# A change to a kernel

A Trainium2 kernel in Tile for eight cores. Each change is traced through the code before it is run; then its result is given, and at the end why.

## The inputs

From the reference program:

~~~python
kernel_name = 'mk_seq_preln_d1_jaxref_r4_5b733f'
~~~

The reference program's inputs, by name, type and shape, before any split over the cores:

~~~text
L0_attn_x: bfloat16 [1, 4096, 256]
L0_attn_w_qkv: bfloat16 [256, 768]
L0_attn_w_out: bfloat16 [256, 256]
L0_ffn_Wg: bfloat16 [8, 256, 256]
L0_ffn_Wu: bfloat16 [8, 256, 256]
L0_ffn_Wd: bfloat16 [8, 256, 256]
L0_ffn_Wr: bfloat16 [256, 8]
L0_ffn_temperature: bfloat16 [1]
~~~

## The kernel

This version passes the check below.

~~~python
import math
import numpy as np
import ml_dtypes
from concourse import bass, mybir
from concourse.libnrt import PhysicalAddress, get_fabric, logical_to_physical_core_id
A = mybir.AluOpType
F = mybir.ActivationFunctionType
X = mybir.AxisListType.X
BF = mybir.dt.bfloat16
F32 = mybir.dt.float32
POOL = mybir.EngineType.Pool
SP = mybir.EngineType.SP
NCORE = 8
TOK = 512
NT = 4
D = 256
H = 16
HD = 16
NE = 8
LOWER = 0.5 - math.log(4.0 / 3.0)
UPPER = 0.5
CENTER = 1.0 / math.e
M = HD + 1
def input_shard_spec():
    return {"L0_attn_x": (None, ("core_a", "core_b", "hbm"), None)}
def _tables():
    half = HD // 2
    inv = (1.0 / 10000.0 ** (np.arange(half, dtype=np.float32) / half)).astype(np.float32)
    fr = np.arange(NCORE * TOK, dtype=np.float32)[:, None] * inv[None, :]
    scale = float(HD ** (-0.25))
    cos = np.cos(fr) * scale
    sin = np.sin(fr) * scale
    cs = np.concatenate([cos, cos, -sin, sin], axis=1)
    cs = cs.reshape(NCORE, NT, 128, 32).transpose(0, 2, 1, 3).reshape(NCORE, 128, NT * 32)
    sel = np.zeros((NCORE, 128, NCORE), np.float32)
    for r in range(NCORE):
        sel[r, :, :r] = 1.0
    percore = np.concatenate([cs, sel], axis=2).astype(ml_dtypes.bfloat16)
    p = np.arange(128)
    ident = np.eye(128)
    caus = (p[:, None] <= p[None, :]) * 1.0
    block = (p[:, None] // HD == np.arange(8 * M)[None, :] // M) * 1.0
    neg = np.where(p[:, None] > p[None, :], -1e30, 0.0)
    cst = np.concatenate([ident, caus, neg, block], axis=1).astype(ml_dtypes.bfloat16)
    par = np.stack([(p // 16) % 2 == 0, (p // 16) % 2 == 1], axis=1)
    tri = np.broadcast_to((np.arange(8)[None, :] < np.arange(8)[:, None]).reshape(1, 64), (128, 64))
    f32c = np.concatenate([par, tri], axis=1).astype(np.float32)
    return percore, cst, f32c
def _zip(*gens):
    gens = [[g, n] for g, n in gens]
    while gens:
        for item in list(gens):
            for _ in range(item[1]):
                try:
                    next(item[0])
                except StopIteration:
                    gens.remove(item)
                    break
def _run(g):
    for _ in g:
        pass
def kernel(tc, ins, outs):
    nc = tc.nc
    V, S, P, T = nc.vector, nc.scalar, nc.gpsimd, nc.tensor
    x_d, out_d = ins["L0_attn_x"], outs[0]
    percore, cst_np, f32_np = _tables()
    t_pc = nc.inline_tensor(percore, name="t_percore")
    t_cst = nc.inline_tensor(cst_np, name="t_cst")
    t_f32 = nc.inline_tensor(f32_np, name="t_f32")
    wsc = nc.dram_tensor("wsc", [2, NE, 256], BF)
    G8 = [list(range(8))]
    with (
        tc.sbuf_pool(name="sb", bufs=1) as sb,
        tc.sbuf_pool(name="wk", bufs=3) as wk,
        tc.psum_pool(name="mm", bufs=6) as mm,
        tc.psum_pool(name="ac", bufs=2) as ac,
    ):
        xs = sb.tile([128, NT, D], BF, name="xs")
        x_v = x_d[0].rearrange("(c p) d -> p c d", p=128)
        for h in range(2):
            nc.sync.dma_start(out=xs[:, 2 * h : 2 * h + 2], in_=x_v[:, 2 * h : 2 * h + 2])
        cst = sb.tile([128, 3 * 128 + 8 * M], BF, name="cst")
        nc.scalar.dma_start(out=cst[:], in_=t_cst[:, :])
        wqkv = sb.tile([128, 2, 768], BF, name="wqkv")
        nc.scalar.dma_start(out=wqkv[:], in_=ins["L0_attn_w_qkv"].rearrange("(k p) f -> p k f", p=128))
        S.preload_act_table_set("natural_log_exp_and_others")
        pid = nc.scalar.partition_id()
        pc = sb.tile([128, NT * 32 + 8], BF, name="pc")
        nc.scalar.dma_start(out=pc[:], in_=t_pc[bass.ds(pid, 1)].rearrange("o p f -> p (o f)"))
        f32c = sb.tile([128, 66], F32, name="f32c")
        nc.sync.dma_start(out=f32c[:], in_=t_f32[:, :])
        wout = sb.tile([128, 2, D], BF, name="wout")
        nc.sync.dma_start(out=wout[:], in_=ins["L0_attn_w_out"].rearrange("(k p) f -> p k f", p=128))
        wr = sb.tile([128, 2, NE], BF, name="wr")
        nc.sync.dma_start(out=wr[:], in_=ins["L0_ffn_Wr"].rearrange("(k p) f -> p k f", p=128))
        tmp_d = ins["L0_ffn_temperature"]
        temp = sb.tile([128, 1], BF, name="temp")
        nc.sync.dma_start(out=temp[:], in_=tmp_d[:].unsqueeze(0).broadcast_to([128, 1]))
        wg = sb.tile([128, NE, 2, 256], BF, name="wg")
        wu = sb.tile([128, NE, 2, 256], BF, name="wu")
        wd = sb.tile([128, NE, 2, 256], BF, name="wd")
        for t, n, s in ((wg, "L0_ffn_Wg", 0), (wu, "L0_ffn_Wu", 0), (wg, "L0_ffn_Wg", 4), (wu, "L0_ffn_Wu", 4)):
            for e in range(s, s + 4, 2):
                nc.sync.dma_start(out=t[:, e : e + 2], in_=ins[n][e : e + 2].rearrange("e (k p) f -> p e k f", p=128))
        for e in range(0, NE, 2):
            nc.sync.dma_start(
                out=wd[:, e : e + 2], in_=ins["L0_ffn_Wd"][e : e + 2].rearrange("e (k p) f -> p e k f", p=128)
            )
        ident = cst[:, 0:128]
        caus = cst[:, 128:256]
        neg = cst[:, 256:384]
        block = cst[:, 384 : 384 + 8 * M]
        par = f32c[:, 0:2]
        tri = f32c[:, 2:66]
        sel = pc[:, NT * 32 : NT * 32 + 8]
        pcv = pc[:, 0 : NT * 32].rearrange("p (c f) -> p c f", f=32)
        wz = sb.tile([128, 512], BF, name="wz")
        V.memset(wz[:], 0.0)
        def warmup(bank, n):
            for _ in range(n):
                T.matmul(bank, wz[:, 0:128], wz[:], start=True, stop=True, skip_group_check=True)
        vext = sb.tile([128, NT, H, M], BF, name="vext")
        V.memset(vext[:], 1.0)
        mhalf = sb.tile([128, 2], F32, name="mhalf")
        V.memset(mhalf[:], -0.5)
        cb = sb.tile([128, 1], F32, name="cb")
        V.memset(cb[:], 0.5 - CENTER)
        eps = sb.tile([128, 1], F32, name="eps")
        V.memset(eps[:], 1e-5)
        xnT = sb.tile([128, 2, TOK], BF, name="xnT")
        kf = sb.tile([128, NT, 256], BF, name="kf")
        qT = sb.tile([128, 2, TOK], BF, name="qT")
        kTm = sb.tile([128, 2, 2, TOK], BF, name="kTm")
        kvl = sb.tile([128, NT, 2, 8 * M], BF, name="kvl")
        tot = sb.tile([128, 2, 8 * M], F32, name="tot")
        cmp_ = sb.tile([128, 2 * M], BF, name="cmp")
        every = sb.tile([128, 8, 2 * M], BF, name="every")
        kvg = sb.tile([128, 2, 8 * M], BF, name="kvg")
        attnT = sb.tile([128, 2, TOK], BF, name="attnT")
        x2 = sb.tile([128, NT, D], F32, name="x2")
        xn2T = sb.tile([128, 2, TOK], BF, name="xn2T")
        lg = sb.tile([128, NT, NE], F32, name="lg")
        hs = sb.tile([128, NE, 2, TOK], BF, name="hs")
        xo = sb.tile([128, NT, D], BF, name="xo")
        wbc = sb.tile([128, 2, NE, 256], BF, name="wbc")
        gath = sb.tile([128, NT, NCORE, D], BF, name="gath")
        rt_ = sb.tile([128, 1], F32, name="rtmp")
        def hsl(h):
            return slice(h * 256, (h + 1) * 256)
        def csl(c):
            return slice(c * 128, (c + 1) * 128)
        mv1 = sb.tile([128, NT, 2], F32, name="mv1")
        rs1 = sb.tile([128, NT], F32, name="rs1")
        def ln1_stats(c):
            st = wk.tile([128, 6], F32, name="st", bufs=4)
            V.bn_stats(out=st[:], in_=xs[:, c])
            return st
        def ln1_aggr(c, st):
            V.bn_aggr(out=mv1[:, c], in_=st[:])
        def ln1_rstd(h):
            hc = slice(2 * h, 2 * h + 2)
            S.activation(out=rs1[:, hc], in_=mv1[:, hc, 1], func=F.Ln, bias=eps[:])
            S.activation(out=rs1[:, hc], in_=rs1[:, hc], func=F.Exp, scale=-0.5)
        def ln1_norm(c):
            xn = wk.tile([128, D], BF, name="xn", bufs=4)
            V.tensor_scalar(
                out=xn[:], in0=xs[:, c], scalar1=mv1[:, c, 0:1], scalar2=rs1[:, c : c + 1],
                op0=A.subtract, op1=A.mult,
            )
            return xn
        def xt(h, xns):
            tp = mm.tile([128, 2, 2, 128], BF, name="tp", tag="mm")
            for i in range(2):
                for k in range(2):
                    T.transpose(tp[:, k, i], xns[i][:, k * 128 : (k + 1) * 128], ident)
            return tp
        def xt_evac(h, tp, copy):
            copy(out=xnT[:, :, hsl(h)], in_=tp[:].rearrange("p k c t -> p k (c t)"))
        def proj(h, col, name, pool=mm, tag="mm"):
            ps = pool.tile([128, 2, 256], F32, name=name, tag=tag)
            for i in range(2):
                for k in range(2):
                    T.matmul(
                        ps[:, i], xnT[:, k, csl(2 * h + i)], wqkv[:, k, col : col + 256],
                        start=(i == 0 and k == 0), stop=k == 1, skip_group_check=True,
                    )
            return ps
        def raw_evac(ps, nm, split=False):
            raw = wk.tile([128, 2, 256], BF, name="raw" + nm)
            if split:
                S.copy(raw[:, 0], ps[:, 0])
                S.copy(raw[:, 1], ps[:, 1])
            else:
                S.copy(raw[:], ps[:])
            return raw
        def rope_m1(raw, h, nm, eng, split=False):
            m1 = wk.tile([128, 2, 256], BF, name="m1" + nm)
            for cs in ((slice(0, 1), slice(1, 2)) if split else (slice(0, 2),)):
                n = cs.stop - cs.start
                eng.tensor_tensor(
                    out=m1[:, cs].rearrange("p c (h j) -> p c h j", j=16),
                    in0=raw[:, cs].rearrange("p c (h j) -> p c h j", j=16),
                    in1=pcv[:, 2 * h + cs.start : 2 * h + cs.stop, 0:16].unsqueeze(2).broadcast_to([128, n, 16, 16]),
                    op=A.mult,
                )
            return m1
        def rope_m2(raw, h, nm, eng):
            m2 = wk.tile([128, 2, 256], BF, name="m2" + nm)
            for i in range(2):
                eng.tensor_tensor(
                    out=m2[:, i].rearrange("p (h s j) -> p h s j", s=2, j=8),
                    in0=raw[:, i].rearrange("p (h s j) -> p h s j", s=2, j=8)[:, :, ::-1, :],
                    in1=pcv[:, 2 * h + i, 16:32]
                    .rearrange("p (s j) -> p s j", s=2)
                    .unsqueeze(1)
                    .broadcast_to([128, 16, 2, 8]),
                    op=A.mult,
                )
            return m2
        def rope_add(m1, m2, nm):
            xr = wk.tile([128, 2, 256], BF, name="xr" + nm)
            V.tensor_tensor(out=xr[:], in0=m1[:], in1=m2[:], op=A.add)
            return xr
        def rope_exp(xr, nm):
            ex = wk.tile([128, 2, 256], BF, name="ex" + nm)
            S.activation(out=ex[:], in_=xr[:], func=F.Exp)
            return ex
        def elu_p1(xr):
            p1 = wk.tile([128, 2, 256], BF, name="p1", bufs=4)
            V.tensor_scalar(out=p1[:], in0=xr[:], scalar1=1.0, scalar2=None, op0=A.add)
            return p1
        def elu_min(ex):
            V.tensor_scalar(out=ex[:], in0=ex[:], scalar1=1.0, scalar2=None, op0=A.min)
        def elu_max(p1, ex, dst):
            V.tensor_tensor(out=dst, in0=p1[:], in1=ex[:], op=A.max)
        def vevac(ps, h):
            S.copy(vext[:, 2 * h : 2 * h + 2, :, 0:16], ps[:].rearrange("p c (h m) -> p c h m", m=16))
        blk2 = block.unsqueeze(1).broadcast_to([128, 2, 8 * M])
        def state(c, kvs, last):
            for hf in range(2):
                T.matmul(
                    kvs[:, hf], kf[:, c, hf * 128 : (hf + 1) * 128],
                    vext[:, c, hf * 8 : hf * 8 + 8].rearrange("p h m -> p (h m)"),
                    start=(c == 0 and hf == 0), stop=c == last, skip_group_check=True,
                )
        def prefix(c, kvs):
            V.tensor_tensor(out=kvl[:, c], in0=kvs[:], in1=blk2, op=A.mult)
        def compact():
            with nc.allow_low_precision(reason="one non-zero term per sum"):
                V.tensor_reduce(
                    out=cmp_[:].rearrange("p (a m) -> p a m", m=M),
                    in_=tot[:].rearrange("p a (h m) -> p a m h", m=M),
                    axis=X,
                    op=A.add,
                )
        selid = sb.tile([128, NCORE, 128], BF, name="selid")
        def recv_init():
            P.tensor_tensor(
                out=selid[:],
                in0=ident.unsqueeze(1).broadcast_to([128, NCORE, 128]),
                in1=sel.unsqueeze(2).broadcast_to([128, NCORE, 128]),
                op=A.mult,
            )
        def recv_sum(bank):
            for r in range(NCORE):
                T.matmul(
                    bank[:, 0 : 2 * M], selid[:, r], every[:, r],
                    start=r == 0, stop=r == NCORE - 1, skip_group_check=True,
                )
        def recv_expand(bank):
            V.tensor_tensor(
                out=kvg[:].rearrange("p a (h m) -> p a h m", m=M),
                in0=bank[:, 0 : 2 * M].rearrange("p (a m) -> p a m", m=M).unsqueeze(2).broadcast_to([128, 2, 8, M]),
                in1=block.rearrange("p (h m) -> p h m", m=M).unsqueeze(1).broadcast_to([128, 2, 8, M]),
                op=A.mult,
            )
        def q_rope_t(ms, qps, first):
            for k in range(2):
                for i in range(2):
                    T.matmul(
                        qps[:, k, csl(i)], ms[:, i, k * 128 : (k + 1) * 128], ident,
                        start=(first and k == 0 and i == 0), stop=not first, skip_group_check=True,
                    )
        def q_exp(qps):
            ex = wk.tile([128, 2, 256], BF, name="exq")
            S.activation(out=ex[:], in_=qps[:], func=F.Exp)
            return ex
        def q_max(h, qps, ex):
            V.scalar_tensor_tensor(
                out=qT[:, :, hsl(h)], in0=qps[:], scalar=1.0, in1=ex[:], op0=A.add, op1=A.max
            )
        def kt_mask(h, kraw):
            for e in range(2):
                P.tensor_scalar(
                    out=kTm[:, e, :, hsl(h)], in0=kraw[:], scalar1=par[:, e : e + 1], scalar2=None, op0=A.mult
                )
        def tr4(src, h, nm, tp=None):
            if tp is None:
                tp = mm.tile([128, 2, 2, 128], BF, name=nm, tag="mm")
            for k in range(2):
                for i in range(2):
                    T.transpose(tp[:, k, i], src[:, 2 * h + i, k * 128 : (k + 1) * 128], ident)
            return tp[:].rearrange("p k c t -> p k (c t)")
        def kt_evac(h, tp, e):
            S.activation(out=kTm[:, e, :, hsl(h)], in_=tp, func=F.Copy, scale=par[:, e : e + 1])
        def sbank():
            at = wk.tile([128, 4, 4, 128], BF, name="at", bufs=3)
            return at, []
        def sneg(sm, n, neg_too):
            n4 = neg.unsqueeze(1).broadcast_to([128, 4, 128])
            for _ in range(n):
                sp = mm.tile([128, 4, 128], F32, name="sp", tag="mm")
                if neg_too:
                    T.matmul(sp[:], ident, n4, start=True, stop=False, skip_group_check=True)
                sm[1].append(sp)
        def smul(c, sm, nact):
            sps = sm[1]
            for hf in range(2):
                for e in range(2):
                    for j in range(4):
                        pr = slice(32 * j, 32 * j + 32)
                        T.matmul(
                            sps[j][:, hf * 2 + e], kTm[pr, e, hf, csl(c)], qT[pr, hf, csl(c)],
                            start=(j >= nact and hf == 0 and e == 0), stop=(hf == 1 and e == 1), skip_group_check=True,
                        )
        def smat(c, nact):
            sm = sbank()
            sneg(sm, nact, True)
            sneg(sm, 4 - nact, False)
            smul(c, sm, nact)
            return sm
        def vmask(sm, j):
            V.tensor_tensor(
                out=sm[0][:, j], in0=sm[1][j][:], in1=caus.unsqueeze(1).broadcast_to([128, 4, 128]), op=A.mult
            )
        def amask(sm, j):
            S.activation(out=sm[0][:, j], in_=sm[1][j][:], func=F.Relu)
        def avmat(c, at, js, first, last=False):
            for n, j in enumerate(js):
                for hf in range(2):
                    for e in range(2):
                        h = hf * 8 + j * 2 + e
                        T.matmul(
                            avs[c][:, h], at[:, j, hf * 2 + e], vext[:, c, h],
                            start=first, stop=last and n == len(js) - 1 and hf == 1 and e == 1, skip_group_check=True,
                        )
                        first = False
        def inter(c, av, kv, last=False):
            for hf in range(2):
                T.matmul(
                    av[:, hf * 8 : hf * 8 + 8].rearrange("p h m -> p (h m)"), qT[:, hf, csl(c)], kv[:, hf],
                    start=False, stop=last, skip_group_check=True,
                )
        def norm_max(c):
            dn = wk.tile([128, H], F32, name="dn")
            V.tensor_scalar(out=dn[:], in0=avs[c][:, :, 16], scalar1=1e-6, scalar2=None, op0=A.max)
            return dn
        def norm_rec(dn):
            V.reciprocal(out=dn[:], in_=dn[:])
        def norm_mul(c, dn):
            a = wk.tile([128, H, HD], BF, name="attn")
            V.tensor_tensor(
                out=a[:], in0=avs[c][:, :, 0:16], in1=dn[:].unsqueeze(2).broadcast_to([128, H, HD]), op=A.mult
            )
            return a[:].rearrange("p h m -> p (h m)")
        avs = [None] * NT
        def av_all(c, sm):
            avs[c] = ac.tile([128, H, M], F32, name="av", tag="ac")
            avmat(c, sm[0], (0, 3), True)
            inter(c, avs[c], kvl[:, c])
            inter(c, avs[c], kvg)
            avmat(c, sm[0], (1, 2), False, True)
        def att_tr(c, a, pool=ac, tag="ac"):
            tp = pool.tile([128, 2, 128], BF, name="tpa", tag=tag)
            for k in range(2):
                T.transpose(tp[:, k], a[:, k * 128 : (k + 1) * 128], ident)
            return tp
        def att_ev(c, tp):
            S.copy(attnT[:, :, csl(c)], tp[:])
        def att_t(c, a):
            att_ev(c, att_tr(c, a, mm, "mm"))
        def oproj(c, pool=mm, tag="mm"):
            po = pool.tile([128, D], F32, name="po", tag=tag)
            T.matmul(po[:], ident, xs[:, c], start=True, stop=False)
            for hf in range(2):
                T.matmul(po[:], attnT[:, hf, csl(c)], wout[:, hf], start=False, stop=hf == 1)
            return po
        mv2 = sb.tile([128, NT, 2], F32, name="mv2")
        rs2 = sb.tile([128, NT], F32, name="rs2")
        nm2 = sb.tile([128, NT], F32, name="nm2")
        def resid(c, po):
            S.copy(x2[:, c], po[:])
        rsa = [sb.tile([128, 1], F32, name=f"rsa{c}") for c in range(2)]
        def ln2_stat(c, po):
            st = wk.tile([128, 6], F32, name="st2")
            V.bn_stats(out=st[:], in_=po[:])
            V.bn_aggr(out=mv2[:, c], in_=st[:])
        def ln2_rstd_one(c):
            lv = wk.tile([128, 1], F32, name="lv")
            S.activation(out=lv[:], in_=mv2[:, c, 1:2], func=F.Ln, bias=eps[:])
            S.activation(out=rsa[c][:], in_=lv[:], func=F.Exp, scale=-0.5)
        def ln2_stats(cs, pos):
            sts = []
            for po in pos:
                st = wk.tile([128, 6], F32, name="st2")
                V.bn_stats(out=st[:], in_=po[:])
                sts.append(st)
            for c, st in zip(cs, sts):
                V.bn_aggr(out=mv2[:, c], in_=st[:])
            return slice(cs[0], cs[-1] + 1)
        def ln2_rstd_act(sl):
            S.activation(out=rs2[:, sl], in_=mv2[:, sl, 1], func=F.Ln, bias=eps[:])
            S.activation(out=rs2[:, sl], in_=rs2[:, sl], func=F.Exp, scale=-0.5)
        def ln2_rstd_pool(sl):
            V.tensor_scalar(out=rs2[:, sl], in0=mv2[:, sl, 1], scalar1=1e-5, scalar2=None, op0=A.add)
            P.tensor_tensor(out=rs2[:, sl], in0=rs2[:, sl], in1=mhalf[:], op=A.pow)
        def ln2(c, po):
            xn2 = wk.tile([128, D], BF, name="xn2", bufs=4)
            V.tensor_scalar(
                out=xn2[:], in0=po[:], scalar1=mv2[:, c, 0:1], scalar2=rsa[c][:],
                op0=A.subtract, op1=A.mult,
            )
            return xn2
        def ln2_bias(sl):
            V.scalar_tensor_tensor(
                out=nm2[:, sl], in0=mv2[:, sl, 0], scalar=-1.0, in1=rs2[:, sl], op0=A.mult, op1=A.mult
            )
        def ln2_act(c, po):
            xn2 = wk.tile([128, D], BF, name="xn2", bufs=4)
            S.activation(
                out=xn2[:], in_=po[:], func=F.Identity, scale=rs2[:, c : c + 1], bias=nm2[:, c : c + 1]
            )
            return xn2
        def ln2_t(c, xn2, tp):
            for k in range(2):
                T.transpose(tp[:, k, c % 2], xn2[:, k * 128 : (k + 1) * 128], ident)
        def ln2_evac(h, tp):
            S.copy(xn2T[:, :, hsl(h)], tp[:].rearrange("p k c t -> p k (c t)"))
        def logits(h, pool, tag):
            pl = pool.tile([128, 2, NE], F32, name="pl", tag=tag)
            for i in range(2):
                for k in range(2):
                    T.matmul(
                        pl[:, i], xn2T[:, k, csl(2 * h + i)], wr[:, k],
                        start=(i == 0 and k == 0), stop=k == 1, skip_group_check=True,
                    )
            return pl
        def logits_evac(h, pl):
            V.tensor_scalar(
                out=lg[:, 2 * h : 2 * h + 2], in0=pl[:], scalar1=rt_[:], scalar2=0.5, op0=A.mult, op1=A.mult
            )
        def gu_mm(h, e, mid=None):
            g = mm.tile([128, 2, 256], F32, name="g", tag="mm")
            u = mm.tile([128, 2, 256], F32, name="u", tag="mm")
            for t, w in ((g, wg), (u, wu)):
                for i in range(2):
                    for k in range(2):
                        T.matmul(
                            t[:, i], w[:, e, k, i * 128 : (i + 1) * 128], xn2T[:, k, hsl(h)],
                            start=(i == 0 and k == 0), stop=k == 1, skip_group_check=True,
                        )
                if t is g and mid is not None:
                    mid()
            return g, u
        def gu_silu(u):
            h, e, pool, g, up = u
            sg = wk.tile([128, 2, 256], BF, name="sg")
            S.activation(out=sg[:], in_=g[:], func=F.Silu)
            u.append(sg)
        def gu_ucopy(u):
            us = wk.tile([128, 2, 256], BF, name="us")
            S.copy(us[:], u[4][:])
            u[4] = us
        def gu_mul(u):
            h, e, pool, g, up, sg = u
            (P if pool else V).tensor_tensor(out=hs[:, e, :, hsl(h)], in0=up[:], in1=sg[:], op=A.mult)
        def wmul(h, e, eng):
            eng.tensor_tensor(
                out=hs[:, e, :, hsl(h)], in0=hs[:, e, :, hsl(h)],
                in1=wbc[:, h, e].unsqueeze(1).broadcast_to([128, 2, 256]), op=A.mult,
            )
        def router(h):
            def rt(name, dt=F32):
                return sb.tile([128, 2, NE], dt, name=f"{name}{h}")
            inh, d1, w0, zz, th, rk = (rt(n) for n in ("inh", "d1", "w0", "zz", "th", "rk"))
            wb = rt("wb", BF)
            t = sb.tile([128, 2, 2, NE], F32, name=f"t{h}")
            u = sb.tile([128, 2, 2, NE], F32, name=f"u{h}")
            pw = sb.tile([128, 2, NE, NE], F32, name=f"pw{h}")
            pe = sb.tile([128, 2, NE, NE], F32, name=f"pe{h}")
            s1 = sb.tile([128, 2], F32, name=f"s1{h}")
            s2 = sb.tile([128, 2], F32, name=f"s2{h}")
            dj = d1[:].unsqueeze(2).broadcast_to([128, 2, NE, NE])
            de = d1[:].unsqueeze(3).broadcast_to([128, 2, NE, NE])
            trib = tri.rearrange("p (e j) -> p e j", j=8).unsqueeze(1).broadcast_to([128, 2, NE, NE])
            S.activation(out=th[:], in_=lg[:, 2 * h : 2 * h + 2], func=F.Tanh)
            S.activation(out=d1[:], in_=th[:], func=F.Abs, scale=0.5, bias=cb[:])
            S.activation(out=t[:, 0], in_=d1[:], func=F.Tanh, scale=-5.0)
            S.activation(out=t[:, 1], in_=d1[:], func=F.Tanh, scale=-0.5 / 0.3)
            yield
            V.tensor_scalar(out=inh[:], in0=th[:], scalar1=0.5, scalar2=0.5, op0=A.mult, op1=A.add)
            yield
            V.tensor_tensor(out=pe[:], in0=dj, in1=de, op=A.is_equal)
            P.tensor_tensor(out=pe[:], in0=pe[:], in1=trib, op=A.mult)
            yield
            V.tensor_scalar(out=u[:], in0=t[:], scalar1=-1.0, scalar2=1.0, op0=A.mult, op1=A.add)
            yield
            V.tensor_tensor(out=pw[:], in0=dj, in1=de, op=A.is_lt)
            P.tensor_tensor(out=pw[:], in0=pw[:], in1=pe[:], op=A.add)
            yield
            V.reciprocal(out=u[:], in_=u[:])
            yield
            V.tensor_scalar(out=zz[:], in0=inh[:], scalar1=LOWER, scalar2=None, op0=A.is_ge)
            yield
            V.scalar_tensor_tensor(out=t[:], in0=t[:], scalar=1.0, in1=u[:], op0=A.add, op1=A.mult)
            yield
            V.scalar_tensor_tensor(out=zz[:], in0=inh[:], scalar=UPPER, in1=zz[:], op0=A.is_le, op1=A.mult)
            yield
            V.tensor_tensor(out=w0[:], in0=t[:, 0], in1=zz[:], op=A.mult)
            yield
            V.tensor_reduce(out=rk[:], in_=pw[:], axis=X, op=A.add)
            yield
            V.tensor_reduce(out=s1[:], in_=w0[:], axis=X, op=A.add)
            yield
            V.scalar_tensor_tensor(out=rk[:], in0=rk[:], scalar=1.5, in1=t[:, 1], op0=A.is_lt, op1=A.mult)
            yield
            V.tensor_scalar(out=s1[:], in0=s1[:], scalar1=1e-8, scalar2=None, op0=A.is_lt)
            yield
            V.tensor_tensor(out=rk[:], in0=rk[:], in1=s1[:].unsqueeze(2).broadcast_to([128, 2, NE]), op=A.mult)
            yield
            V.tensor_tensor(out=w0[:], in0=w0[:], in1=rk[:], op=A.add)
            yield
            V.tensor_reduce(out=s2[:], in_=w0[:], axis=X, op=A.add)
            yield
            V.tensor_scalar(out=s2[:], in0=s2[:], scalar1=1e-8, scalar2=None, op0=A.max)
            yield
            V.reciprocal(out=s2[:], in_=s2[:])
            yield
            V.tensor_tensor(out=wb[:], in0=w0[:], in1=s2[:].unsqueeze(2).broadcast_to([128, 2, NE]), op=A.mult)
            wbs[h] = wb
        wbs = [None, None]
        def weights(h, wb):
            tpw = ac.tile([NE, 2, 128], BF, name="tpw", tag="ac")
            wT = sb.tile([NE, 256], BF, name=f"wT{h}")
            for c in range(2):
                T.transpose(tpw[:, c], wb[:, c], ident)
            S.copy(wT[:], tpw[:].rearrange("e c t -> e (c t)"))
            nc.sync.dma_start(out=wsc[h], in_=wT[:])
            nc.sync.dma_start(out=wbc[:, h], in_=wsc[h].unsqueeze(0).broadcast_to([128, NE, 256]))
        def down_mm(c, pool, tag):
            y = pool.tile([128, D], F32, name="yo", tag=tag)
            for e in range(NE):
                for i in range(2):
                    T.matmul(
                        y[:], hs[:, e, i, csl(c)], wd[:, e, i],
                        start=(e == 0 and i == 0), stop=(e == NE - 1 and i == 1), skip_group_check=True,
                    )
            return y
        def down_ev(c, y):
            V.tensor_tensor(out=xo[:, c], in0=y[:], in1=x2[:, c], op=A.add)
        def send_out(cc, c):
            ov = out_d[0].rearrange("(r c p) d -> p c r d", p=128, c=NT)
            for arm in tc.SwitchCoreId([POOL, SP], n=128):
                r = arm.logical % 8
                if r == 0:
                    nc.sync.dma_start(out=ov[:, c, 0], in_=xo[:, c])
                    cc.wait_inc(cc.sems[1 + c], 7 * 8, acquire=[gath[:, c, 1:8]])
                    nc.sync.dma_start(out=ov[:, c, 1:8], in_=gath[:, c, 1:8])
                else:
                    dst = PhysicalAddress.from_phys(
                        logical_to_physical_core_id(arm.logical - r, arm.node_id_4), node_id=arm.node_id_4
                    )
                    mask = get_fabric().get_dma_mask(arm.pa.rid, int(arm.pa.se_id), dst.rid, int(dst.se_id))
                    engs = [i for i in range(16) if mask >> i & 1][-8:]
                    cc.remote_dma(
                        gath[:, c, r], xo[:, c], remote_sem=cc.sems[1 + c], pid=dst.pnc,
                        routing_id=dst.rid, dma_engine_mask=sum(1 << i for i in engs),
                    )
        def S_copy(out, in_):
            S.copy(out, in_)
        def body(cc):
            wbk = mm.tile([128, 512], F32, name="warm", tag="mm")
            warmup(wbk[:], 8)
            st = [ln1_stats(0), ln1_stats(1)]
            ln1_aggr(0, st[0])
            ln1_aggr(1, st[1])
            ln1_rstd(0)
            st += [ln1_stats(2), ln1_stats(3)]
            ln1_aggr(2, st[2])
            xn = [ln1_norm(0)]
            ln1_aggr(3, st[3])
            xn.append(ln1_norm(1))
            ln1_rstd(1)
            recv_init()
            tpa = xt(0, xn[0:2])
            xt_evac(0, tpa, S_copy)
            xn += [ln1_norm(2), ln1_norm(3)]
            tpb = xt(1, xn[2:4])
            xt_evac(1, tpb, V.tensor_copy)
            kp0 = proj(0, 256, "kp")
            rk0 = raw_evac(kp0, "k", True)
            kp1 = proj(1, 256, "kp")
            vp0 = proj(0, 512, "vp")
            vp1 = proj(1, 512, "vp")
            qp0 = proj(0, 0, "qp")
            qp1 = proj(1, 0, "qp")
            rk1 = raw_evac(kp1, "k")
            m10, m20 = rope_m1(rk0, 0, "k", V, True), rope_m2(rk0, 0, "k", V)
            m11 = rope_m1(rk1, 1, "k", V)
            xk0 = rope_add(m10, m20, "k")
            m21 = rope_m2(rk1, 1, "k", V)
            vevac(vp0, 0)
            ek0 = rope_exp(xk0, "k")
            pk0 = elu_p1(xk0)
            xk1 = rope_add(m11, m21, "k")
            rq0 = raw_evac(qp0, "q")
            ek1 = rope_exp(xk1, "k")
            rq1 = raw_evac(qp1, "q")
            elu_min(ek0)
            pk1 = elu_p1(xk1)
            elu_max(pk0, ek0, kf[:, 0:2])
            vevac(vp1, 1)
            mq0 = rope_m1(rq0, 0, "q", P)
            mq1 = rope_m1(rq1, 1, "q", P)
            kvt = ac.tile([128, 2, 8 * M], F32, name="kvt", tag="ac")
            kvb = ac.tile([128, 512], F32, name="kvs", tag="ac")
            kvs = kvb[:, 0 : 16 * M].rearrange("p (a m) -> p a m", a=2)
            warmup(wbk[:], 3)
            state(0, kvs, 2)
            state(0, kvt, 3)
            state(1, kvt, 3)
            tk0 = tr4(kf, 0, "tpk")
            nq0 = rope_m2(rq0, 0, "q", V)
            elu_min(ek1)
            V.reciprocal(out=rt_[:], in_=temp[:])
            elu_max(pk1, ek1, kf[:, 2:4])
            qps0 = mm.tile([128, 2, 256], F32, name="qps", tag="mm")
            q_rope_t(nq0, qps0, True)
            q_rope_t(mq0, qps0, False)
            eq0 = q_exp(qps0)
            nq1 = rope_m2(rq1, 1, "q", V)
            prefix(1, kvs)
            state(2, kvt, 3)
            state(3, kvt, 3)
            tk1 = tr4(kf, 1, "tpk")
            state(1, kvs, 2)
            kt_evac(0, tk0, 0)
            kt_evac(0, tk0, 1)
            V.tensor_tensor(out=tot[:], in0=kvt[:], in1=blk2, op=A.mult)
            elu_min(eq0)
            compact()
            inc = cc.remote_dma_broadcast_einops(every[:], cmp_[:], remote_sem=cc.sems[0], repeat="R p f -> S p R f")
            qps1 = mm.tile([128, 2, 256], F32, name="qps", tag="mm")
            q_rope_t(nq1, qps1, True)
            q_rope_t(mq1, qps1, False)
            q_max(0, qps0, eq0)
            eq1 = q_exp(qps1)
            kraw1 = wk.tile([128, 2, 256], BF, name="kraw", bufs=1)
            S.copy(kraw1[:], tk1)
            kt_mask(1, kraw1)
            s0 = smat(0, 2)
            prefix(2, kvs)
            state(2, kvs, 2)
            elu_min(eq1)
            amask(s0, 0)
            vmask(s0, 3)
            amask(s0, 1)
            vmask(s0, 2)
            s1 = sbank()
            sneg(s1, 1, True)
            cc.wait_inc(cc.sems[0], inc, acquire=[every[:]])
            rb = kvb[:, 512 - 2 * M : 512]
            recv_sum(rb)
            sneg(s1, 2, True)
            sneg(s1, 1, False)
            smul(1, s1, 3)
            recv_expand(rb)
            prefix(3, kvs)
            avs[0] = ac.tile([128, H, M], F32, name="av", tag="ac")
            avmat(0, s0[0], (3, 0, 2, 1), True)
            inter(0, avs[0], kvg, True)
            amask(s1, 0)
            amask(s1, 1)
            vmask(s1, 3)
            amask(s1, 2)
            d0 = norm_max(0)
            norm_rec(d0)
            wb2 = mm.tile([128, 512], F32, name="warm2", tag="mm")
            warmup(wb2[:], 2)
            a0 = norm_mul(0, d0)
            q_max(1, qps1, eq1)
            av_all(1, s1)
            tpa0 = att_tr(0, a0)
            att_ev(0, tpa0)
            d1 = norm_max(1)
            norm_rec(d1)
            s2 = smat(2, 3)
            a1 = norm_mul(1, d1)
            tpa1 = att_tr(1, a1)
            att_ev(1, tpa1)
            po0 = oproj(0, ac, "ac")
            vmask(s2, 3)
            amask(s2, 0)
            ln2_stat(0, po0)
            amask(s2, 1)
            ln2_rstd_one(0)
            po1 = oproj(1, ac, "ac")
            warmup(wb2[:], 4)
            ln2_stat(1, po1)
            n0 = ln2(0, po0)
            ln2_rstd_one(1)
            amask(s2, 2)
            n1 = ln2(1, po1)
            resid(0, po0)
            resid(1, po1)
            tpA = mm.tile([128, 2, 2, 128], BF, name="tp2", tag="mm")
            s3 = sbank()
            sneg(s3, 2, True)
            ln2_t(0, n0, tpA)
            sneg(s3, 2, False)
            ln2_t(1, n1, tpA)
            smul(3, s3, 2)
            V.tensor_copy(out=xn2T[:, :, hsl(0)], in_=tpA[:].rearrange("p k c t -> p k (c t)"))
            vmask(s3, 3)
            amask(s3, 0)
            vmask(s3, 2)
            amask(s3, 1)
            lut = sb.tile([128, 1], BF, name="lut")
            S.activation(out=lut[:], in_=s3[0][:, 1, 0, 0:1], func=F.Silu)
            def U(h, e, pool=False, mid=None):
                return [h, e, pool, *gu_mm(h, e, mid)]
            def step(g, n):
                for _ in range(n):
                    next(g, None)
            u0 = U(0, 0)
            gu_silu(u0)
            av_all(2, s2)
            av_all(3, s3)
            d2 = norm_max(2)
            norm_rec(d2)
            d3 = norm_max(3)
            a2 = norm_mul(2, d2)
            norm_rec(d3)
            u1 = U(0, 1)
            tpa2 = att_tr(2, a2)
            att_ev(2, tpa2)
            a3 = norm_mul(3, d3)
            gu_mul(u0)
            tpa3 = att_tr(3, a3)
            att_ev(3, tpa3)
            gu_silu(u1)
            L0 = logits(0, mm, "mm")
            logits_evac(0, L0)
            r0 = router(0)
            pos = []
            def oprojs():
                pos.append(oproj(2, ac, "ac"))
                pos.append(oproj(3, ac, "ac"))
            u2 = U(0, 2, mid=oprojs)
            po2, po3 = pos
            gu_mul(u1)
            step(r0, 1)
            sB = ln2_stats((2, 3), (po2, po3))
            ln2_rstd_pool(sB)
            gu_silu(u2)
            step(r0, 3)
            gu_mul(u2)
            step(r0, 1)
            u3 = U(0, 3)
            ln2_bias(slice(2, 4))
            n2 = ln2_act(2, po2)
            gu_silu(u3)
            step(r0, 4)
            gu_mul(u3)
            u4 = U(0, 4)
            gu_silu(u4)
            n3 = ln2_act(3, po3)
            step(r0, 6)
            gu_mul(u4)
            u5 = U(0, 5, True)
            gu_silu(u5)
            tpB = mm.tile([128, 2, 2, 128], BF, name="tp2", tag="mm")
            ln2_t(2, n2, tpB)
            ln2_t(3, n3, tpB)
            step(r0, 4)
            ln2_evac(1, tpB)
            gu_ucopy(u5)
            gu_mul(u5)
            step(r0, 2)
            u6 = U(0, 6)
            L1 = logits(1, mm, "mm")
            logits_evac(1, L1)
            gu_silu(u6)
            step(r0, 9)
            r1 = router(1)
            step(r1, 1)
            resid(2, po2)
            resid(3, po3)
            gu_mul(u6)
            step(r1, 2)
            u7 = U(0, 7)
            gu_silu(u7)
            step(r1, 4)
            gu_mul(u7)
            v0 = U(1, 0, True)
            weights(0, wbs[0])
            gu_silu(v0)
            gu_ucopy(v0)
            gu_mul(v0)
            step(r1, 5)
            v1 = U(1, 1)
            gu_silu(v1)
            step(r1, 2)
            gu_mul(v1)
            step(r1, 2)
            v2 = U(1, 2)
            gu_silu(v2)
            step(r1, 2)
            gu_mul(v2)
            step(r1, 9)
            v3 = U(1, 3)
            gu_silu(v3)
            gu_mul(v3)
            v4 = U(1, 4, True)
            gu_silu(v4)
            gu_ucopy(v4)
            weights(1, wbs[1])
            gu_mul(v4)
            v5 = U(1, 5)
            gu_silu(v5)
            wmul(0, 0, V)
            gu_mul(v5)
            v6 = U(1, 6)
            gu_silu(v6)
            wmul(0, 1, V)
            wmul(0, 2, V)
            gu_mul(v6)
            v7 = U(1, 7)
            gu_silu(v7)
            for e in range(3, NE):
                wmul(0, e, P if e > 5 else V)
            gu_mul(v7)
            y = [down_mm(0, ac, "ac"), down_mm(1, ac, "ac")]
            down_ev(0, y[0])
            for e in range(NE):
                wmul(1, e, P if e > 5 else V)
                if e == 2:
                    down_ev(1, y[1])
            y += [down_mm(2, mm, "mm"), down_mm(3, mm, "mm")]
            for c in range(2, NT):
                down_ev(c, y[c])
        with tc.collective(replica_groups=G8, shared_outs=[every[:], gath[:]], sems=1 + NT) as cc:
            with tc.manual_schedule(engines={mybir.EngineType.PE, mybir.EngineType.Activation, mybir.EngineType.DVE}):
                body(cc)
            for c in range(NT):
                send_out(cc, c)
~~~

## The check

Each version is built for the chip and then run in the instruction-level simulator with its race detector on. The run must end, and the outputs must be finite and agree with the reference within bounds. A version can fail by a data race, a semaphore race, a deadlock, NaN or inf, wrong values, a read of memory that it has not written, or a refusal by the build. The simulator fills memory that was never written with NaN and refuses most reads of bytes that still belong to an earlier tile. Tile gives a tile its slot at its first write; tiles of one tag take their slots in the order in which the code first writes them, while other ready work may be reordered; a deadlock over slots is found when the kernel is built.

## Change 1, to the kernel above

~~~diff
--- before.py
+++ after.py
@@ -38,9 +38,10 @@
     percore = np.concatenate([cs, sel], axis=2).astype(ml_dtypes.bfloat16)
     p = np.arange(128)
     ident = np.eye(128)
-    caus = (p[:, None] <= p[None, :]) * 1.0
+    q = np.arange(64)
+    caus = ((p % 64)[:, None] <= q[None, :]) * 1.0
     block = (p[:, None] // HD == np.arange(8 * M)[None, :] // M) * 1.0
-    neg = np.where(p[:, None] > p[None, :], -1e30, 0.0)
+    neg = np.where((p % 64)[:, None] > q[None, :], -1e30, 0.0)
     cst = np.concatenate([ident, caus, neg, block], axis=1).astype(ml_dtypes.bfloat16)
     par = np.stack([(p // 16) % 2 == 0, (p // 16) % 2 == 1], axis=1)
     tri = np.broadcast_to((np.arange(8)[None, :] < np.arange(8)[:, None]).reshape(1, 64), (128, 64))
@@ -79,7 +80,7 @@
         x_v = x_d[0].rearrange("(c p) d -> p c d", p=128)
         for h in range(2):
             nc.sync.dma_start(out=xs[:, 2 * h : 2 * h + 2], in_=x_v[:, 2 * h : 2 * h + 2])
-        cst = sb.tile([128, 3 * 128 + 8 * M], BF, name="cst")
+        cst = sb.tile([128, 256 + 8 * M], BF, name="cst")
         nc.scalar.dma_start(out=cst[:], in_=t_cst[:, :])
         wqkv = sb.tile([128, 2, 768], BF, name="wqkv")
         nc.scalar.dma_start(out=wqkv[:], in_=ins["L0_attn_w_qkv"].rearrange("(k p) f -> p k f", p=128))
@@ -107,9 +108,9 @@
                 out=wd[:, e : e + 2], in_=ins["L0_ffn_Wd"][e : e + 2].rearrange("e (k p) f -> p e k f", p=128)
             )
         ident = cst[:, 0:128]
-        caus = cst[:, 128:256]
-        neg = cst[:, 256:384]
-        block = cst[:, 384 : 384 + 8 * M]
+        caus = cst[:, 128:192]
+        neg = cst[:, 192:256]
+        block = cst[:, 256 : 256 + 8 * M]
         par = f32c[:, 0:2]
         tri = f32c[:, 2:66]
         sel = pc[:, NT * 32 : NT * 32 + 8]
@@ -132,6 +133,7 @@
         qT = sb.tile([128, 2, TOK], BF, name="qT")
         kTm = sb.tile([128, 2, 2, TOK], BF, name="kTm")
         kvl = sb.tile([128, NT, 2, 8 * M], BF, name="kvl")
+        kva = sb.tile([128, NT, 2, 8 * M], BF, name="kva")
         tot = sb.tile([128, 2, 8 * M], F32, name="tot")
         cmp_ = sb.tile([128, 2 * M], BF, name="cmp")
         every = sb.tile([128, 8, 2 * M], BF, name="every")
@@ -243,6 +245,15 @@
                     vext[:, c, hf * 8 : hf * 8 + 8].rearrange("p h m -> p (h m)"),
                     start=(c == 0 and hf == 0), stop=c == last, skip_group_check=True,
                 )
+        def state_a(c, bank):
+            for hf in range(2):
+                T.matmul(
+                    bank[:, hf], kf[0:64, c, hf * 128 : (hf + 1) * 128],
+                    vext[0:64, c, hf * 8 : hf * 8 + 8].rearrange("p h m -> p (h m)"),
+                    start=hf == 0, stop=True, skip_group_check=True,
+                )
+        def prefix_a(c, bank):
+            V.tensor_tensor(out=kva[:, c], in0=bank[:], in1=blk2, op=A.mult)
         def prefix(c, kvs):
             V.tensor_tensor(out=kvl[:, c], in0=kvs[:], in1=blk2, op=A.mult)
         def compact():
@@ -291,7 +302,7 @@
             )
         def kt_mask(h, kraw):
             for e in range(2):
-                P.tensor_scalar(
+                V.tensor_scalar(
                     out=kTm[:, e, :, hsl(h)], in0=kraw[:], scalar1=par[:, e : e + 1], scalar2=None, op0=A.mult
                 )
         def tr4(src, h, nm, tp=None):
@@ -304,47 +315,58 @@
         def kt_evac(h, tp, e):
             S.activation(out=kTm[:, e, :, hsl(h)], in_=tp, func=F.Copy, scale=par[:, e : e + 1])
         def sbank():
-            at = wk.tile([128, 4, 4, 128], BF, name="at", bufs=3)
+            at = wk.tile([128, 4, 2, 4, 64], BF, name="at", bufs=2)
             return at, []
         def sneg(sm, n, neg_too):
-            n4 = neg.unsqueeze(1).broadcast_to([128, 4, 128])
+            n8 = neg.unsqueeze(1).broadcast_to([128, 8, 64])
             for _ in range(n):
-                sp = mm.tile([128, 4, 128], F32, name="sp", tag="mm")
+                sp = mm.tile([128, 2, 4, 64], F32, name="sp", tag="mm")
                 if neg_too:
-                    T.matmul(sp[:], ident, n4, start=True, stop=False, skip_group_check=True)
+                    T.matmul(
+                        sp[:].rearrange("p c g t -> p (c g) t"), ident, n8,
+                        start=True, stop=False, skip_group_check=True,
+                    )
                 sm[1].append(sp)
-        def smul(c, sm, nact):
+        def smul(h, sm, nact):
             sps = sm[1]
-            for hf in range(2):
-                for e in range(2):
-                    for j in range(4):
-                        pr = slice(32 * j, 32 * j + 32)
-                        T.matmul(
-                            sps[j][:, hf * 2 + e], kTm[pr, e, hf, csl(c)], qT[pr, hf, csl(c)],
-                            start=(j >= nact and hf == 0 and e == 0), stop=(hf == 1 and e == 1), skip_group_check=True,
-                        )
-        def smat(c, nact):
-            sm = sbank()
-            sneg(sm, nact, True)
-            sneg(sm, 4 - nact, False)
-            smul(c, sm, nact)
-            return sm
+            for i in range(2):
+                for hf in range(2):
+                    for e in range(2):
+                        for s in range(2):
+                            t0 = (2 * h + i) * 128 + s * 64
+                            for j in range(4):
+                                pr = slice(32 * j, 32 * j + 32)
+                                T.matmul(
+                                    sps[j][s * 64 : s * 64 + 64, i, hf * 2 + e],
+                                    kTm[pr, e, hf, t0 : t0 + 64], qT[pr, hf, t0 : t0 + 64],
+                                    start=(j >= nact and i == 0 and hf == 0 and e == 0),
+                                    stop=(i == 1 and hf == 1 and e == 1), skip_group_check=True,
+                                )
         def vmask(sm, j):
             V.tensor_tensor(
-                out=sm[0][:, j], in0=sm[1][j][:], in1=caus.unsqueeze(1).broadcast_to([128, 4, 128]), op=A.mult
+                out=sm[0][:, j].rearrange("p c g t -> p (c g) t"), in0=sm[1][j][:].rearrange("p c g t -> p (c g) t"),
+                in1=caus.unsqueeze(1).broadcast_to([128, 8, 64]), op=A.mult,
             )
         def amask(sm, j):
             S.activation(out=sm[0][:, j], in_=sm[1][j][:], func=F.Relu)
-        def avmat(c, at, js, first, last=False):
-            for n, j in enumerate(js):
+        def avmat(c, at, s, js, first):
+            pr = slice(64 * s, 64 * s + 64)
+            for j in js:
                 for hf in range(2):
                     for e in range(2):
                         h = hf * 8 + j * 2 + e
                         T.matmul(
-                            avs[c][:, h], at[:, j, hf * 2 + e], vext[:, c, h],
-                            start=first, stop=last and n == len(js) - 1 and hf == 1 and e == 1, skip_group_check=True,
+                            avs[c][pr, h], at[pr, j, c % 2, hf * 2 + e], vext[pr, c, h],
+                            start=first, stop=False, skip_group_check=True,
                         )
                         first = False
+        def inter_a(c):
+            for hf in range(2):
+                T.matmul(
+                    avs[c][64:128, hf * 8 : hf * 8 + 8].rearrange("p h m -> p (h m)"),
+                    qT[:, hf, c * 128 + 64 : c * 128 + 128], kva[:, c, hf],
+                    start=hf == 0, stop=False, skip_group_check=True,
+                )
         def inter(c, av, kv, last=False):
             for hf in range(2):
                 T.matmul(
@@ -364,12 +386,15 @@
             )
             return a[:].rearrange("p h m -> p (h m)")
         avs = [None] * NT
-        def av_all(c, sm):
-            avs[c] = ac.tile([128, H, M], F32, name="av", tag="ac")
-            avmat(c, sm[0], (0, 3), True)
-            inter(c, avs[c], kvl[:, c])
-            inter(c, avs[c], kvg)
-            avmat(c, sm[0], (1, 2), False, True)
+        def av_intra(c, sm, pool, tag, js=(3, 0, 1, 2)):
+            avs[c] = pool.tile([128, H, M], F32, name="av", tag=tag)
+            avmat(c, sm[0], 0, js, True)
+            inter_a(c)
+            avmat(c, sm[0], 1, js, False)
+        def av_inter(c):
+            if c:
+                inter(c, avs[c], kvl[:, c])
+            inter(c, avs[c], kvg, True)
         def att_tr(c, a, pool=ac, tag="ac"):
             tp = pool.tile([128, 2, 128], BF, name="tpa", tag=tag)
             for k in range(2):
@@ -434,6 +459,8 @@
         def ln2_t(c, xn2, tp):
             for k in range(2):
                 T.transpose(tp[:, k, c % 2], xn2[:, k * 128 : (k + 1) * 128], ident)
+        def ln2_evac_one(c, tp, copy):
+            copy(out=xn2T[:, :, csl(c)], in_=tp[:, :, c % 2])
         def ln2_evac(h, tp):
             S.copy(xn2T[:, :, hsl(h)], tp[:].rearrange("p k c t -> p k (c t)"))
         def logits(h, pool, tag):
@@ -653,80 +680,78 @@
             qps1 = mm.tile([128, 2, 256], F32, name="qps", tag="mm")
             q_rope_t(nq1, qps1, True)
             q_rope_t(mq1, qps1, False)
+            kab = ac.tile([128, 2, 8 * M], F32, name="kab", tag="ac")
+            state_a(0, kab)
             q_max(0, qps0, eq0)
             eq1 = q_exp(qps1)
             kraw1 = wk.tile([128, 2, 256], BF, name="kraw", bufs=1)
             S.copy(kraw1[:], tk1)
-            kt_mask(1, kraw1)
-            s0 = smat(0, 2)
+            s0 = sbank()
+            sneg(s0, 3, True)
+            sneg(s0, 1, False)
+            smul(0, s0, 3)
+            prefix_a(0, kab)
             prefix(2, kvs)
             state(2, kvs, 2)
-            elu_min(eq1)
+            state_a(1, kab)
             amask(s0, 0)
             vmask(s0, 3)
             amask(s0, 1)
-            vmask(s0, 2)
-            s1 = sbank()
-            sneg(s1, 1, True)
+            amask(s0, 2)
+            prefix_a(1, kab)
             cc.wait_inc(cc.sems[0], inc, acquire=[every[:]])
             rb = kvb[:, 512 - 2 * M : 512]
             recv_sum(rb)
-            sneg(s1, 2, True)
-            sneg(s1, 1, False)
-            smul(1, s1, 3)
             recv_expand(rb)
             prefix(3, kvs)
-            avs[0] = ac.tile([128, H, M], F32, name="av", tag="ac")
-            avmat(0, s0[0], (3, 0, 2, 1), True)
-            inter(0, avs[0], kvg, True)
-            amask(s1, 0)
-            amask(s1, 1)
-            vmask(s1, 3)
-            amask(s1, 2)
+            av_intra(0, s0, mm, "mm")
+            av_inter(0)
+            av_intra(1, s0, ac, "ac")
+            av_inter(1)
             d0 = norm_max(0)
             norm_rec(d0)
-            wb2 = mm.tile([128, 512], F32, name="warm2", tag="mm")
-            warmup(wb2[:], 2)
+            elu_min(eq1)
             a0 = norm_mul(0, d0)
+            d1 = norm_max(1)
+            norm_rec(d1)
+            kab = ac.tile([128, 2, 8 * M], F32, name="kab", tag="ac")
+            state_a(2, kab)
+            a1 = norm_mul(1, d1)
             q_max(1, qps1, eq1)
-            av_all(1, s1)
+            kt_mask(1, kraw1)
+            s2 = sbank()
+            sneg(s2, 2, True)
             tpa0 = att_tr(0, a0)
             att_ev(0, tpa0)
-            d1 = norm_max(1)
-            norm_rec(d1)
-            s2 = smat(2, 3)
-            a1 = norm_mul(1, d1)
+            sneg(s2, 1, True)
+            sneg(s2, 1, False)
+            po0 = oproj(0, mm, "mm")
             tpa1 = att_tr(1, a1)
             att_ev(1, tpa1)
-            po0 = oproj(0, ac, "ac")
-            vmask(s2, 3)
+            smul(1, s2, 3)
+            ln2_stat(0, po0)
+            prefix_a(2, kab)
+            po1 = oproj(1, ac, "ac")
+            state_a(3, kab)
             amask(s2, 0)
-            ln2_stat(0, po0)
-            amask(s2, 1)
             ln2_rstd_one(0)
-            po1 = oproj(1, ac, "ac")
-            warmup(wb2[:], 4)
             ln2_stat(1, po1)
             n0 = ln2(0, po0)
             ln2_rstd_one(1)
+            amask(s2, 1)
+            prefix_a(3, kab)
+            n1 = ln2(1, po1)
+            vmask(s2, 3)
+            av_intra(2, s2, mm, "mm")
             amask(s2, 2)
-            n1 = ln2(1, po1)
+            tpA = mm.tile([128, 2, 2, 128], BF, name="tp2", tag="mm")
+            ln2_t(0, n0, tpA)
+            ln2_t(1, n1, tpA)
+            V.tensor_copy(out=xn2T[:, :, hsl(0)], in_=tpA[:].rearrange("p k c t -> p k (c t)"))
             resid(0, po0)
             resid(1, po1)
-            tpA = mm.tile([128, 2, 2, 128], BF, name="tp2", tag="mm")
-            s3 = sbank()
-            sneg(s3, 2, True)
-            ln2_t(0, n0, tpA)
-            sneg(s3, 2, False)
-            ln2_t(1, n1, tpA)
-            smul(3, s3, 2)
-            V.tensor_copy(out=xn2T[:, :, hsl(0)], in_=tpA[:].rearrange("p k c t -> p k (c t)"))
-            vmask(s3, 3)
-            amask(s3, 0)
-            vmask(s3, 2)
-            amask(s3, 1)
             lut = sb.tile([128, 1], BF, name="lut")
-            S.activation(out=lut[:], in_=s3[0][:, 1, 0, 0:1], func=F.Silu)
+            S.activation(out=lut[:], in_=s2[0][:, 2, 0, 0, 0:1], func=F.Silu)
             def U(h, e, pool=False, mid=None):
                 return [h, e, pool, *gu_mm(h, e, mid)]
             def step(g, n):
@@ -734,8 +759,9 @@
                     next(g, None)
             u0 = U(0, 0)
             gu_silu(u0)
-            av_all(2, s2)
-            av_all(3, s3)
+            av_inter(2)
+            av_intra(3, s2, ac, "ac")
+            av_inter(3)
             d2 = norm_max(2)
             norm_rec(d2)
             d3 = norm_max(3)
~~~

### Trace

1. Hunks in order.
- `caus` and `neg` become [128, 64] tables over `p % 64`; `cst` becomes 256 + 8·M columns, with the views recut.
- A new SBUF tile `kva` [128, 4, 2, 136] bf16 is added.
- `state_a` and `prefix_a` are added: 64-row matmuls into a PSUM tile `kab` (tag "ac"), then DVE into `kva`.
- `kt_mask` moves from `P` to `V`.
- `sbank` has `at` as [128, 4, 2, 4, 64] with bufs 2. `sneg`, `smul`, `vmask` and `avmat` work on 64-token blocks; `smat` goes.
- `inter_a`, `av_intra` and `av_inter` replace `av_all`; `ln2_evac_one` is unused.
- The body is reordered: `s0` covers chunks 0 and 1, `s2` covers chunks 2 and 3. `s1`, `s3` and the `wb2` warmups go. No semaphore is changed.

2. Does `cst` still match its load? The numpy side is 128 + 64 + 64 + 136 = 392 columns and the tile is 256 + 136 = 392. `block` starts at 256 on both sides. Consistent. SBUF gains 4·2·136·2 = 2176 B for `kva`. `at` stays 4·2·4·64·2 = 4096 B per slot and loses one slot, so the total falls.

3. `smul` layout. Each `sp` is 2·4·64 fp32 = 2 KiB, one bank. For s=0 the output is partitions 0:64, for s=1 64:128, with K=32 at row 32j. Does the second `start=True` (i=0, hf=0, e=0, s=1) wipe the first? The Trainium skill's PSUM page says a first matmul clears the bank only on the quadrants it writes, so s=0 clears quadrants 0 and 1 and s=1 clears 2 and 3. At i=1 the columns have clear bits and are overwritten. For j < nact, the `neg` matmul has started the whole bank and every block adds to it. Each j has its own tile, so row tiles 32j do not share a bank. This is sound.

4. `kab` as an accumulator. hf=0 starts and clears the bank on all four quadrants; hf=1 with `start=False` finds clear bits in its own columns and overwrites. `state_a(1, kab)` comes after `prefix_a(0, kab)` in code order, so the write waits for that read. The result is the first 64 tokens' state of each chunk, as its use in `inter_a` requires.

5. The av bank. `avmat(c, sm[0], 0, js, True)` starts on quadrants 0 and 1. `inter_a` starts on quadrants 2 and 3 at hf=0, and hf=1 overwrites its heads 8..15. `avmat(..., 1, js, False)` then adds on partitions 64:128, where `inter_a` set all 272 columns. `av_inter` adds over all 128 partitions. Bits are right. Could row tiles 0:64 and 64:128 collide in one bank? The s=0 writes go to quadrants 0 and 1, the s=1 writes to 2 and 3; `inter_a` spans all rows, so it shares rows with both. The printed lines show no same-quadrant pair from disjoint row tiles.

6. Slots of tag "ac" (2).
- At `state_a(0, kab)`: `kvt` had its last read in the `tot` line, so `kvb` and `kab` make two.
- `av_intra(1, s0, ac, "ac")`: `kab` ended at `prefix_a(1, kab)` and `kvb` at `recv_expand`/`prefix(3, kvs)`, both earlier.
- Second `kab` with av1: two. `tpa0` needs av1 freed by `norm_mul(1, d1)`, which stands earlier on DVE. `tpa1` follows `att_ev(0, tpa0)`; `po1` follows `att_ev(1, tpa1)`.
- av3 comes after `resid(1, po1)` and `prefix_a(3, kab)`. `tpa2` with av3 makes two, and `tpa3` comes after.
No cycle.

7. Slots of tag "mm" (6). qps1 + four `sp` of `s0` + av0 = six, the peak. For `s2`, `q_max(1, qps1, eq1)` and `norm_mul(0, d0)` precede it, so it is four `sp` + `po0` = five. At av2, three `sp` have masks earlier; `po0`, `sp` 2 and av2 are live. `tp2` and g/u then fit. No deadlock.

8. Writers before readers for `s0`. `amask(s0, 0)`, `vmask(s0, 3)`, `amask(s0, 1)` and `amask(s0, 2)` all precede `av_intra(0, s0, mm, "mm")`. All four j planes are written, each covering both chunks. `kva[:, 0]` and `kva[:, 1]` come from `prefix_a` before that too. `qT` and `kTm` for h=0 come from `q_max(0, ...)` and `kt_evac`. Closed.

9. The same question for `s2`. The order is `amask(s2, 0)`, ..., `amask(s2, 1)`, `prefix_a(3, kab)`, `n1 = ln2(1, po1)`, `vmask(s2, 3)`, `av_intra(2, s2, mm, "mm")`, and only then `amask(s2, 2)`. The default `js=(3, 0, 1, 2)` applies, with no override. `avmat(2, at, 0, ...)` therefore reads planes 3, 0, 1, then `at[0:64, 2, 0, 0..3]`; the s=1 call reads `at[64:128, 2, 0, ...]`. Nothing has written plane 2 of this tile.

10. Does anything put `amask(s2, 2)` ahead? Dependencies follow the order in which instructions are traced: the matmul's read is recorded first, so the later ScalarE write is ordered after it as a write-after-read. `manual_schedule` covers PE, Activation and DVE, and there is no edge by which the matmul would wait for the write. So the read comes before the write on every schedule.

11. What does plane 2 hold? `s2` is the second `at` tile of two slots. In an unused slot the bytes were never written, hence NaN fill. In `s0`'s old slot they are bytes of an earlier tile, whose read is refused. Either way it is a read of data that this tile has not written, before any output could be compared. The first offending matmul is chunk 2, s=0, j=2, hf=0, e=0.

12. Remaining places. `kt_mask` on `V` reads SBUF `kraw1` and `par`, which is legal, and it precedes `smul(1, s2, 3)`. `elu_min(eq1)` precedes `q_max(1, ...)`. `lut` reads plane 2 after `amask(s2, 2)`. `av_intra(3, s2, ...)` also follows it. `kva[:, 2]` and `kva[:, 3]` are written before their readers.

13. Weighing: layouts, bits and slots close; step 9 is certain on every schedule. The forecast is a read of unwritten `at[:, 2]` by `av_intra(2, s2, ...)`, with NaN as the less likely label for the same fault.

Verdict before the run: it reads memory that it has not written, or goes out of bounds (chance of passing: 3 in 100).

### Result

The version read memory that it had not written, or went out of bounds.

~~~text
concourse.bass_interp.WorkerFailure: Worker process crashed during simulation: 1 (exit code 1), 2 (exit code 1), 3 (exit code 1), 4 (exit code 1), 5 (exit code 1), 6 (exit code 1), 7 (exit code 1), 8 (exit code 1)
Worker 1 raised RuntimeError: Attempt to read data for sbuf tensor at_557 (id: 83) accessed memory that's uninitialized
(The other workers' errors are in this exception's `raised`, and on stderr.)
~~~

## Trying a fix

Step 9 found it. The message's `at_557` is the `at` tile of `s2`: `av_intra(2, s2, mm, "mm")` reads plane j=2 before `amask(s2, 2)` fills it. The repair puts that ScalarE write ahead of the read, as for `s0`.

~~~diff
--- before.py
+++ after.py
@@ -743,6 +743,6 @@
             n1 = ln2(1, po1)
             vmask(s2, 3)
+            amask(s2, 2)
             av_intra(2, s2, mm, "mm")
-            amask(s2, 2)
             tpA = mm.tile([128, 2, 2, 128], BF, name="tp2", tag="mm")
             ln2_t(0, n0, tpA)
~~~

All four planes of `s2` now have their writer before `av_intra(2, s2, mm, "mm")`. `amask(s2, 2)` waits only for `smul(1, s2, 3)`, which stands earlier on PE, so no cycle over slots arises, and no tile is added. With four `sp` tiles, `po0` and av2 the tag "mm" holds at most six. The remaining risk is a fault in the later body that the crash hid. Chance of passing: 90 in 100.

The patched version passed the check.

The run confirms that the moved line closes the fault; the patched version was not run on a chip. It cures: each engine keeps its own order, and the j=2 products now wait for the Relu that they need. Nothing of the change is given up. "waits only for `smul(1, s2, 3)`" is too narrow: on ScalarE the mask also stands behind `ln2_rstd_one(1)`, which needs `ln2_stat(1, po1)`.

## Why change 1 failed

By the code and the check, a tile region that the core's own instructions fill must be written by an earlier line than its reader, since dependencies follow traced order. Before the change `av_all(2, s2)` stood after `amask(s2, 2)`, which protected the read. A chip would be harmed too (not run): by the code's order it would multiply leftover SBUF bytes into chunk 2's attention for the heads of j=2.

The trace in hindsight. The forecast was right. Steps 9 and 10 decide the case, and both hold. The message says that the bytes were uninitialised. Step 7 overcounts without harm: all four masks of `s0` stand before `av_intra(0, s0, mm, "mm")`, so in code order qps1, four `sp` and av0 need not be live together. The failing run ended before any output was compared, so it does not confirm the bit checks of steps 3 to 5. That this version was built and reached the simulator agrees with steps 6 and 7, which found no deadlock over slots. The patched version keeps the lines that steps 3 to 7 examine, and it passed.

To carry over. When a product is moved ahead or regrouped, list each plane its loop reads, default arguments included, and find for every plane a writing line that stands earlier in the code.
